# A change to a kernel

A Trainium2 kernel in Tile. Each change is traced through the code before it is run; then its result is given, and at the end why.

## The kernel

This version passes the check below.

~~~python
from contextlib import ExitStack
import concourse.bass as bass
import concourse.tile as tile
from concourse.ap import dram_disjoint_views
from concourse import mybir
from concourse.masks import make_identity
from concourse._compat import with_exitstack
F32 = mybir.dt.float32
U32 = mybir.dt.uint32
BF16 = mybir.dt.bfloat16
AF = mybir.ActivationFunctionType
ALU = mybir.AluOpType
AX = mybir.AxisListType
PSUM = bass.MemoryType.PSUM
DRAM = bass.MemoryType.DRAM
P = 128
TOPK = 4
PER = P - 2
BIG = float(2**23)
@with_exitstack
def kernel_body(
    ctx: ExitStack,
    tc: tile.TileContext,
    x: bass.AP,
    adjT: bass.AP,
    l0_w1: bass.AP,
    l0_b1: bass.AP,
    l0_w2: bass.AP,
    l0_b2: bass.AP,
    l1_w: bass.AP,
    l1_a: bass.AP,
    l2_ws: bass.AP,
    l2_wn: bass.AP,
    l3_k: bass.AP,
    l3_b: bass.AP,
    out: bass.AP,
):
    nc = tc.nc
    N, D = x.shape
    assert D == P
    T = -(-N // P)
    TAIL = N - (T - 1) * P
    KBS = [(k0, min(512, N - k0)) for k0 in range(0, N, 512)]
    NKB = len(KBS)
    GROUPS = [(t, min(t + 4, T)) for t in range(0, T, 4)]
    L0_RES = 5
    TAIL_RES = 6
    def width(t):
        return TAIL if t == T - 1 else P
    def cols(t):
        return slice(t * P, t * P + width(t))
    consts = ctx.enter_context(tc.tile_pool(name="consts", bufs=1))
    keep = ctx.enter_context(tc.tile_pool(name="keep", bufs=1))
    small = ctx.enter_context(tc.tile_pool(name="small", bufs=2))
    lay = ctx.enter_context(tc.tile_pool(name="lay", bufs=1))
    big = ctx.enter_context(tc.tile_pool(name="big", bufs=4))
    dram = ctx.enter_context(tc.tile_pool(name="dram", bufs=1, space=DRAM))
    ps_s = ctx.enter_context(tc.tile_pool(name="ps_s", bufs=2, space=PSUM))
    ps_a = ctx.enter_context(tc.tile_pool(name="ps_a", bufs=1, space=PSUM))
    ident = consts.tile([P, P], F32, name="ident")
    make_identity(nc, ident)
    ones = consts.tile([P, P], F32, name="ones")
    nc.vector.memset(ones, 1.0)
    ln_eps = consts.tile([P, 1], F32, name="ln_eps")
    nc.vector.memset(ln_eps, 1e-5)
    d2_eps = consts.tile([P, 1], F32, name="d2_eps")
    nc.vector.memset(d2_eps, 1e-10)
    xs = keep.tile([P, T, D], F32, name="xs")
    nc.vector.memset(xs[:, T - 1, :], 0.0)
    nc.scalar.dma_start(xs[:, : T - 1, :], x[: (T - 1) * P, :].rearrange("(t p) f -> p t f", p=P))
    nc.scalar.dma_start(xs[:TAIL, T - 1, :], x[(T - 1) * P :, :])
    def load_w(name, w):
        t = consts.tile([P, P], F32, name=name)
        nc.scalar.dma_start(t, w)
        return t
    def load_b(name, b):
        t = consts.tile([P, P], F32, name=name)
        nc.scalar.dma_start(t, bass.AP(tensor=b.tensor, offset=b.offset, ap=[[0, P], [1, P]]))
        return t
    w1, w2 = load_w("w1", l0_w1), load_w("w2", l0_w2)
    wg = load_w("wg", l1_w)
    ws, wn = load_w("ws", l2_ws), load_w("wn", l2_wn)
    w3 = load_w("w3", l3_k)
    b1, b2, b3 = load_b("b1", l0_b1), load_b("b2", l0_b2), load_b("b3", l3_b)
    a_nat = consts.tile([P, 2], F32, name="a_nat")
    with nc.allow_non_contiguous_dma(reason="256 elements"):
        nc.scalar.dma_start(
            a_nat, bass.AP(tensor=l1_a.tensor, offset=l1_a.offset, ap=[[1, P], [P, 2]])
        )
    ident_b = consts.tile([P, P], BF16, name="ident_b")
    nc.vector.tensor_copy(ident_b, ident)
    ones_b = consts.tile([P, P], BF16, name="ones_b")
    nc.vector.memset(ones_b, 1.0)
    node_id = consts.tile([P, T], F32, name="node_id")
    nc.gpsimd.iota(node_id, [[P, T]], base=0, channel_multiplier=1, allow_small_or_imprecise_dtypes=True)
    behind = consts.tile([P, T], F32, name="behind")
    nc.gpsimd.iota(behind[:, : T - 1], [[-P, T - 1]], base=N - P, channel_multiplier=0, allow_small_or_imprecise_dtypes=True)
    nc.vector.memset(behind[:, T - 1 :], 0.0)
    starts = consts.tile([P, T - 1], F32, name="starts")
    nc.gpsimd.iota(starts, [[PER, T - 1]], base=PER, channel_multiplier=0, allow_small_or_imprecise_dtypes=True)
    forty = consts.tile([P, 1], F32, name="forty")
    nc.vector.memset(forty, 40.0)
    zero = consts.tile([P, 2 * T], F32, name="zero")
    nc.vector.memset(zero, 0.0)
    tri = consts.tile([P, P], BF16, name="tri")
    nc.gpsimd.affine_select(
        out=tri, in_=ones_b, pattern=[[-1, P]], compare_op=ALU.is_ge, fill=0.0, base=0, channel_multiplier=1
    )
    pick = ident[:, 0:2]
    one_b = ones_b[:, 0:1]
    order_d = dram.tile([P * T, 2], F32, name="order_d")
    nowhere = consts.tile([P, T, 2], F32, name="nowhere")
    nc.vector.memset(nowhere[:, :, 0:1], 1e6)
    nc.vector.memset(nowhere[:, :, 1:2], -1e5)
    nc.scalar.dma_start(order_d.rearrange("(p t) c -> p t c", t=T), nowhere)
    LAST = -(-(N - (T - 1) * PER + 3) // 16) * 16
    HALF = KBS[NKB // 2][0]
    table = dram.tile([P * (T - 1) + LAST, N + 1], F32, name="table")
    turn = [0]
    def evacuate(dst, src):
        turn[0] ^= 1
        if turn[0]:
            nc.vector.tensor_copy(dst, src)
        else:
            nc.scalar.copy(dst, src)
    def pin(ins):
        return tc.keep_in_program_order(ins)
    def acc(b):
        return ps_a.tile([P, 512], F32, name=f"acc{b}")
    def span(g):
        return slice(GROUPS[g][0] * P, min(GROUPS[g][1] * P, N))
    def layernorm_relu(dst, g):
        t0, t1 = GROUPS[g]
        n = t1 - t0
        st = small.tile([P, 4, 6], F32, name="ln_st")
        mv = small.tile([P, 4, 2], F32, name="ln_mv")
        rs = small.tile([P, 4], F32, name="ln_rs")
        for t in range(t0, t1):
            nc.vector.bn_stats(st[:, t - t0, :], xs[:, t, :])
            nc.vector.bn_aggr(mv[:, t - t0, :], st[:, t - t0, :])
        root = nc.scalar.activation(rs[:, :n], mv[:, :n, 1], AF.Sqrt, bias=ln_eps)
        nc.vector.reciprocal(rs[:, :n], rs[:, :n])
        nm = small.tile([P, 4], F32, name="ln_nm")
        nc.vector.scalar_tensor_tensor(
            nm[:, :n], mv[:, :n, 0], -1.0, rs[:, :n], op0=ALU.mult, op1=ALU.mult
        )
        for t in range(t0, t1):
            o = t - t0
            nc.scalar.activation(
                dst[:, t, :],
                xs[:, t, :],
                AF.Relu,
                scale=rs[:, o : o + 1],
                bias=nm[:, o : o + 1],
            )
        return root
    def scale_nodes(dst, src, v, t0, t1):
        nc.vector.tensor_tensor(
            dst[:, t0:t1, :],
            src[:, t0:t1, :],
            v[:, t0:t1, None].to_broadcast([P, t1 - t0, D]),
            ALU.mult,
        )
    def inv_sqrt(name, v):
        r = small.tile([P, T], F32, name=name + "_s")
        nc.scalar.activation(r, v, AF.Sqrt)
        d = keep.tile([P, T], F32, name=name)
        nc.vector.reciprocal(d, r)
        return d
    def transposed(dst, src, g, copy=evacuate):
        t0, t1 = GROUPS[g]
        p = ps_s.tile([P, 512], F32, name="ps")
        for t in range(t0, t1):
            o = (t - t0) * P
            nc.tensor.transpose(
                p[:, o : o + width(t)], src[: width(t), t, :], ident[: width(t), : width(t)]
            )
        copy(dst[:, span(g)], p[:, : span(g).stop - span(g).start])
    def node_product(srcT, w, g, use, behind=False):
        t0, t1 = GROUPS[g]
        p = ps_s.tile([P, 4, P], F32, name="ps")
        for t in range(t0, t1):
            if w is None:
                nc.tensor.transpose(p[: width(t), t - t0, :], srcT[:, cols(t)], ident)
            else:
                mm = nc.tensor.matmul(
                    p[: width(t), t - t0, :], srcT[:, cols(t)], w, start=True, stop=True
                )
                if behind and t == t0:
                    pin(mm)
        for t in range(t0, t1):
            use(t, p[: width(t), t - t0, :])
    resident = {}
    pools = {}
    def chunk(i):
        if i in resident:
            return resident[i]
        if i >= T - pools["n"]:
            c = resident[i] = pools["res"].tile([P, N + 1], F32, name=f"res{i}")
        else:
            c = big.tile([P, N + 1], F32, name="chunk", tag="big")
        pin(nc.sync.dma_start(c[: width(i), :N], adjT[i * P : i * P + width(i), :]))
        return c
    def aggregate(y, done, more=None, kept=0):
        out = [acc(b) for b in range(NKB)]
        last = T - pools["n"]
        def product(i, b):
            k0, n = KBS[b]
            w = width(i)
            nc.tensor.matmul(
                out[b][:, :n],
                y[:w, i, :],
                chunk(i)[:w, k0 : k0 + n],
                start=(i == 0),
                stop=(i == T - 1),
            )
        for i in range(last):
            if more is not None:
                more(i)
            resident[i] = chunk(i)
            for b in range(NKB):
                product(i, b)
            if i < last - kept:
                del resident[i]
            if i % 2 and last + i // 2 < T:
                chunk(last + i // 2)
        if more is not None:
            for i in range(last, T):
                more(i)
        for b in range(NKB):
            for i in range(last, T):
                product(i, b)
            if b:
                done(b - 1, out)
        done(NKB - 1, out)
    NG = len(GROUPS)
    degs = keep.tile([P, T], F32, name="degs")
    nc.vector.memset(degs, 1.0)
    rows_open = ExitStack()
    res_rows = rows_open.enter_context(tc.tile_pool(name="rows", bufs=1))
    pools.update(res=res_rows, n=L0_RES)
    l0 = ExitStack()
    res = l0.enter_context(tc.tile_pool(name="l0_res", bufs=1))
    sums = [ps_s.tile([P, 512], F32, name="ps") for _ in range(2)]
    h0 = lay.tile([P, T, D], F32, name="h0", tag="Z")
    h0T = lay.tile([P, N], F32, name="h0T", tag="T")
    y1 = lay.tile([P, T, D], F32, name="y1", tag="Y")
    hw2 = lay.tile([P, T, D], F32, name="hw2", tag="H")
    nc.vector.memset(y1[:, T - 1, :], 0.0)
    nc.vector.memset(hw2[:, T - 1, :], 0.0)
    def weighted(g, part):
        t0, t1 = GROUPS[g]
        if part == 0:
            p = acc(g % 2)
            for t in range(t0, t1):
                o = (t - t0) * P
                mm = nc.tensor.transpose(
                    p[:, o : o + width(t)], h0[: width(t), t, :], ident[: width(t), : width(t)]
                )
                if t == t0:
                    pin(mm)
            nc.scalar.copy(h0T[:, span(g)], p[:, : span(g).stop - span(g).start])
            return
        dst, w = ((y1, w1), (hw2, w2))[part - 1]
        p = acc(2 * part + g % 2)
        for t in range(t0, t1):
            o = (t - t0) * P
            mm = nc.tensor.matmul(
                p[: width(t), o : o + P], h0T[:, cols(t)], w, start=True, stop=True
            )
            if t == t0:
                pin(mm)
        for a, e, n in ((t0, min(t1, T - 1), P), (max(t0, T - 1), t1, TAIL)):
            if a < e:
                (nc.scalar.copy, nc.vector.tensor_copy)[part - 1](
                    dst[:n, a:e, :],
                    p[:n, (a - t0) * P : (e - t0) * P].rearrange("p (t f) -> p t f", f=P),
                )
    for g in range(NG):
        layernorm_relu(h0, g)
    for i in range(T):
        c = chunk(i)
        w = width(i)
        if 3 <= i < 3 + 3 * NG:
            weighted((i - 3) // 3, i % 3)
        for b, (k0, n) in enumerate(KBS):
            g = 32 * (b % 4)
            nc.tensor.matmul(
                sums[b // 4][g : g + 32, :n],
                ones[:w, :32],
                c[:w, k0 : k0 + n],
                start=(i == 0),
                stop=(i == T - 1),
            )
    sum_rows = lay.tile([P, 1024], F32, name="sum_rows", tag="U")
    for half, p0, p1 in ((0, 0, 128), (1, 0, 32 * (NKB - 5)), (1, 32 * (NKB - 5), 32 * (NKB - 4))):
        n = KBS[4 * half + p0 // 32][1]
        evacuate(sum_rows[p0:p1, 512 * half : 512 * half + n], sums[half][p0:p1, :n])
    pd = [acc(j) for j in range(4)]
    for b, (t0, t1) in enumerate(GROUPS):
        j = b % 4
        for t in range(t0, t1):
            o = 512 * (b // 4) + P * (t % 4)
            nc.tensor.matmul(
                pd[j][: width(t), t : t + 1],
                sum_rows[32 * j : 32 * j + 1, o : o + width(t)],
                ones[32 * j : 32 * j + 1, :1],
                start=True,
                stop=True,
            )
    for b, (t0, t1) in enumerate(GROUPS):
        e = min(t1, T - 1)
        evacuate(degs[:, t0:e], pd[b % 4][:, t0:e])
    evacuate(degs[:TAIL, T - 1 :], pd[(NG - 1) % 4][:TAIL, T - 1 : T])
    dinv = inv_sqrt("dinv", degs)
    nc.gpsimd.tensor_tensor(xs, xs, b2[:, None, :].to_broadcast([P, T, D]), ALU.add)
    for t0, t1 in GROUPS:
        scale_nodes(y1, y1, dinv, t0, t1)
    uT = lay.tile([P, N], F32, name="u1T", tag="U")
    z = lay.tile([P, T, D], F32, name="z", tag="Z")
    zT = lay.tile([P, N], F32, name="zT", tag="T")
    sq = keep.tile([P, T, 1], F32, name="sq")
    parts = res.tile([P, T, 3], BF16, name="parts")
    rest = res.tile([P, T, 2], F32, name="rest")
    sq_rows = res.tile([3, N], BF16, name="sq_rows")
    nc.vector.memset(z[:, T - 1, :], 0.0)
    def make_z(t, p):
        w = width(t)
        nc.vector.scalar_tensor_tensor(
            z[:w, t, :], p, dinv[:w, t : t + 1], b1[:w, :], op0=ALU.mult, op1=ALU.add
        )
    def to_z(g, s1):
        t0, t1 = GROUPS[g]
        k0, n = KBS[g]
        evacuate(uT[:, k0 : k0 + n], s1[g][:, :n])
        node_product(uT, None, g, make_z)
        zv = z[:, t0:t1, :]
        nc.vector.scalar_tensor_tensor(zv, zv, 0.1, zv, op0=ALU.mult, op1=ALU.max)
        for t in range(t0, t1):
            junk = small.tile([P, D], F32, name="junk")
            nc.scalar.activation(junk, z[:, t, :], AF.Square, accum_out=sq[:, t, :])
        transposed(zT, z, g)
        r0, r1, r2 = sq[:, t0:t1, :], rest[:, t0:t1, 0:1], rest[:, t0:t1, 1:2]
        b0, b1_, b2_ = (parts[:, t0:t1, c : c + 1] for c in range(3))
        nc.vector.tensor_scalar(b0, r0, -0.5, None, op0=ALU.mult)
        nc.vector.scalar_tensor_tensor(r1, r0, -0.5, b0, op0=ALU.mult, op1=ALU.subtract)
        nc.vector.tensor_copy(b1_, r1)
        nc.vector.tensor_tensor(r2, r1, b1_, ALU.subtract)
        nc.vector.tensor_copy(b2_, r2)
        p = ps_s.tile([P, 512], F32, name="ps")
        for t in range(t0, t1):
            o = (t - t0) * P
            w = width(t)
            nc.tensor.matmul(
                p[:3, o : o + w], parts[:w, t, :], ident_b[:w, :w], start=True, stop=True
            )
        evacuate(sq_rows[:, span(g)], p[:3, : span(g).stop - span(g).start])
    aggregate(y1, to_z)
    wgT = consts.tile([P, P], F32, name="wgT")
    wga = consts.tile([P, 2], F32, name="wga")
    rep = consts.tile([P, P], F32, name="rep")
    wrow = consts.tile([P, P], F32, name="wrow")
    p = ps_s.tile([P, 512], F32, name="ps")
    pin(nc.tensor.transpose(p[:, :P], wg, ident))
    nc.vector.tensor_copy(wgT, p[:, :P])
    p = ps_s.tile([P, 512], F32, name="ps")
    nc.tensor.matmul(p[:, :2], wgT, a_nat, start=True, stop=True)
    nc.vector.tensor_copy(wga, p[:, :2])
    nc.vector.tensor_scalar(rep, ones, wga[:, 1:2], None, op0=ALU.mult)
    nc.tensor.matmul(
        p[:, P : 2 * P], wga[:, 1:2].to_broadcast([P, P]), ident, start=True, stop=True
    )
    nc.vector.tensor_copy(wrow, p[:, P : 2 * P])
    top_v = res.tile([P, T, 8], F32, name="top_v")
    top_i = res.tile([P, T, 8], U32, name="top_i")
    strips = []
    nc.vector.memset(top_v[:, T - 1, :], 0.0)
    for t in range(T):
        w = width(t)
        s = big.tile([P, N + 1], F32, name="strip", tag="big")[:, :N]
        zz = [acc(b) for b in range(NKB)]
        for b, (k0, n) in enumerate(KBS):
            mm = nc.tensor.matmul(
                zz[b][:w, :n], zT[:, cols(t)], zT[:, k0 : k0 + n], start=True, stop=False
            )
            if t == 1 and b == 0:
                pin(mm)
        for b, (k0, n) in enumerate(KBS):
            nc.tensor.matmul(
                zz[b][:w, :n], ones_b[:3, :w], sq_rows[:, k0 : k0 + n], start=False, stop=True
            )
            nc.scalar.copy(s[:w, k0 : k0 + n], zz[b][:w, :n])
        strips.append(s)
        nc.vector.max(top_v[:w, t, :], s[:w, :])
        if t < T - 2:
            nc.vector.max_index(top_i[:w, t, :], top_v[:w, t, :], s[:w, :])
    near_u = res.tile([P, T, TOPK], U32, name="near_u")
    near_t = small.tile([P, T, TOPK], U32, name="near_t")
    def row_numbers(w, t0, t1):
        i, q, u = (v[:w, t0:t1, :TOPK] for v in (top_i, near_t, near_u))
        nc.vector.tensor_scalar(q, i, 7, None, op0=ALU.logical_shift_right)
        nc.vector.tensor_scalar(u, i, 127, None, op0=ALU.bitwise_and)
        nc.vector.scalar_tensor_tensor(u, u, float(T), q, op0=ALU.mult, op1=ALU.add)
    def find_last(t):
        w = width(t)
        pin(nc.vector.max_index(top_i[:w, t, :], top_v[:w, t, :], strips[t][:w, :]))
    sim = res.tile([P, T, TOPK], F32, name="sim")
    pin(
        nc.vector.scalar_tensor_tensor(
            sim, top_v[:, :, :TOPK], -2.0, sq.to_broadcast([P, T, TOPK]), op0=ALU.mult, op1=ALU.add
        )
    )
    pin(nc.vector.tensor_scalar(sim, sim, 0.0, None, op0=ALU.max))
    nc.scalar.activation(sim, sim, AF.Sqrt, bias=d2_eps)
    nc.scalar.activation(sim, sim, AF.Exp, scale=-0.5)
    find_last(T - 2)
    row_numbers(P, 0, T - 1)
    deg2 = small.tile([P, T, 1], F32, name="deg2")
    pin(nc.vector.tensor_reduce(deg2, sim, AX.X, ALU.add))
    deg2s = small.tile([P, T], F32, name="deg2s")
    pin(nc.vector.tensor_tensor(deg2s, deg2[:, :, 0], degs, ALU.add))
    dinv2 = inv_sqrt("dinv2", deg2s)
    y2 = lay.tile([P, T, D], F32, name="y2", tag="Y")
    ydr = dram.tile([P * T, D], F32, name="ydr")
    for i in range(2):
        resident[i] = chunk(i)
    for t0, t1 in ((0, T // 2), (T // 2, T)):
        for t in range(t0, t1):
            if t % 2:
                nc.scalar.mul(y2[:, t, :], hw2[:, t, :], dinv2[:, t : t + 1])
            else:
                nc.vector.tensor_scalar(
                    y2[:, t, :], hw2[:, t, :], dinv2[:, t : t + 1], None, op0=ALU.mult
                )
        pin(
            nc.sync.dma_start(
                ydr.rearrange("(p t) f -> p t f", t=T)[:, t0:t1, :], y2[:, t0:t1, :]
            )
        )
    find_last(T - 1)
    row_numbers(TAIL, T - 1, T)
    simd = res.tile([P, T, TOPK], F32, name="simd")
    nc.vector.tensor_tensor(
        simd, sim, dinv2[:, :, None].to_broadcast([P, T, TOPK]), ALU.mult
    )
    def add_near(t, late=False):
        w = width(t)
        for k in range(TOPK):
            g = res.tile([P, D], F32, name="gath", bufs=24)
            nc.gpsimd.indirect_dma_start(
                out=g[:w, :],
                out_offset=None,
                in_=ydr[:, :],
                in_offset=bass.IndirectOffsetOnAxis(ap=near_u[:w, t, k : k + 1], axis=0),
            )
            term = nc.vector.scalar_tensor_tensor(
                xs[:w, t, :],
                g[:w, :],
                simd[:w, t, k : k + 1],
                xs[:w, t, :],
                op0=ALU.mult,
                op1=ALU.add,
            )
            if late and k == 0:
                pin(term)
    def vec(name, n=T, dt=F32):
        return keep.tile([P, n], dt, name=name)
    u2T = lay.tile([P, N], F32, name="u2T", tag="U")
    h1 = lay.tile([P, T, D], F32, name="h1", tag="H")
    hT = lay.tile([P, N], F32, name="h1T", tag="T")
    row_all = lay.tile([P, N], F32, name="row_all", tag="Z")
    r_nat, c_nat = vec("r_nat"), vec("c_nat")
    nc.vector.memset(r_nat[:, T - 1 :], -1e30)
    nc.vector.memset(c_nat[:, T - 1 :], -1e30)
    def add_l0(t, p):
        w = width(t)
        nc.vector.scalar_tensor_tensor(
            xs[:w, t, :], p, dinv2[:w, t : t + 1], xs[:w, t, :], op0=ALU.mult, op1=ALU.add
        )
    def to_x1(g, s2):
        k0, n = KBS[g]
        nc.scalar.copy(u2T[:, k0 : k0 + n], s2[g][:, :n])
        node_product(u2T, None, g, add_l0)
    own = keep.tile([P, T, P], BF16, name="own")
    r_ps = []
    def terms(g):
        t0, t1 = GROUPS[g]
        k0, n = KBS[g]
        if not r_ps:
            r_ps.append(acc(0))
        transposed(hT, h1, g, nc.scalar.copy)
        p = ps_s.tile([P, 512], F32, name="ps")
        nc.tensor.matmul(p[:, :n], rep, hT[:, k0 : k0 + n], start=True, stop=True)
        nc.scalar.copy(row_all[:, k0 : k0 + n], p[:, :n])
        for t in range(t0, t1):
            nc.tensor.transpose(
                r_ps[0][: width(t), t : t + 1], row_all[:1, cols(t)], ident[:1, :1]
            )
        nc.vector.tensor_copy(r_nat[:, t0:t1], r_ps[0][:, t0:t1])
    def last_terms(g):
        t0, t1 = GROUPS[g]
        k0, n = KBS[g]
        prod = res.tile([P, 4, D], F32, name="prod")
        nc.vector.tensor_tensor(
            prod[:, : t1 - t0, :],
            h1[:, t0:t1, :],
            wrow[:, None, :].to_broadcast([P, t1 - t0, D]),
            ALU.mult,
        )
        e = min(t1, T - 1)
        nc.vector.tensor_reduce(r_nat[:, t0:e], prod[:, : e - t0, :], AX.X, ALU.add)
        if e < t1:
            nc.vector.tensor_reduce(
                r_nat[:TAIL, e:t1], prod[:TAIL, e - t0 : t1 - t0, :], AX.X, ALU.add
            )
        p = ps_s.tile([P, 512], F32, name="ps")
        for t in range(t0, t1):
            w = width(t)
            o = (t - t0) * P
            nc.tensor.transpose(
                p[:, o : o + w], r_nat[:w, t : t + 1].to_broadcast([w, P]), ident[:w, :w]
            )
        return nc.scalar.copy(row_all[:, k0 : k0 + n], p[:, :n])
    c_ps = []
    def column_terms(g):
        if not c_ps:
            c_ps.append(acc(1))
        for t in range(*GROUPS[g]):
            pin(
                nc.tensor.matmul(
                    c_ps[0][: width(t), t : t + 1], hT[:, cols(t)], wga[:, 0:1], start=True, stop=True
                )
            )
    def own_tiles(g, pool):
        t0, t1 = GROUPS[g]
        for c0, c1, w in ((t0, min(t1, T - 1), P), (max(t0, T - 1), t1, TAIL)):
            n = c1 - c0
            if n <= 0:
                continue
            rows_ = row_all[:w, c0 * P : c0 * P + n * w].rearrange("p (t f) -> p t f", f=w)
            mine = r_nat[:w, c0:c1, None].to_broadcast([w, n, w])
            eq = pool.tile([P, 4, P], BF16, name="eq", tag="spare")[:w, :n, :w]
            pin(nc.vector.tensor_tensor(eq, rows_, mine, ALU.is_equal))
            nc.vector.tensor_tensor(
                eq, eq, tri[:w, None, :w].to_broadcast([w, n, w]), ALU.mult
            )
            o = own[:w, c0:c1, :w]
            nc.vector.tensor_tensor(o, rows_, mine, ALU.is_le)
            nc.vector.tensor_tensor(o, o, eq, ALU.subtract)
    late = {0: (15,), 1: (16,), 2: (17,), 3: (18, 19), 4: ()}
    def done_l0(g, s2):
        to_x1(g, s2)
        if g < NG - 1:
            layernorm_relu(h1, g)
            for t in late[g]:
                add_near(t, late=True)
        if 1 <= g < NG - 1:
            terms(g - 1)
        if g == NG - 1:
            last_terms(g - 1)
        if g > 2:
            column_terms(g - 3)
        if g in (2, 3):
            own_tiles(g - 2, res)
    for t in range(15):
        add_near(t)
    aggregate(y2, done_l0, kept=4)
    transposed(hT, h1, NG - 2, nc.scalar.copy)
    column_terms(NG - 3)
    for t in range(GROUPS[-1][0], T):
        add_near(t, late=True)
    layernorm_relu(h1, NG - 1)
    last_row = last_terms(NG - 1)
    transposed(hT, h1, NG - 1, nc.scalar.copy)
    column_terms(NG - 2)
    with tc.issue_after(last_row.ins):
        tables = nc.scalar.preload_act_table_set("natural_log_exp_and_others")
    l0.close()
    l1 = ExitStack()
    flags = l1.enter_context(tc.tile_pool(name="l1_flags", bufs=3))
    spare = l1.enter_context(tc.tile_pool(name="l1_spare", bufs=1))
    row_turn = [0]
    def rowtile(name):
        i = row_turn[0]
        row_turn[0] = (i + 1) % L0_RES
        return res_rows.tile([P, N + 1], F32, name=name, tag=f"res{T - L0_RES + i}")
    cnt, cn = (acc(2), acc(3)), (acc(4), acc(5))
    def node_max(name, v, p):
        hi = small.tile([P, 1], F32, name="hi_n")
        nc.vector.tensor_reduce(hi, v, AX.X, ALU.max)
        nc.tensor.matmul(p, hi.to_broadcast([P, P]), ident, start=True, stop=True)
        top = vec(name, 1)
        nc.vector.tensor_reduce(top, p, AX.X, ALU.max)
        return top
    rmax = node_max("rmax", r_nat, r_ps[0][:, 256:384])
    r_n = vec("r_n")
    nc.vector.tensor_scalar(r_n, r_nat, rmax, None, op0=ALU.subtract)
    w_n = vec("w_n")
    with tc.issue_after(tables.ins):
        nc.scalar.activation(w_n, r_n, AF.Exp, scale=0.01)
    pay = keep.tile([P, T, 2], F32, name="pay")
    nc.vector.tensor_copy(pay[:, :, 0], node_id)
    nc.vector.tensor_copy(pay[:, :, 1], r_n)
    later = vec("later")
    nc.vector.memset(later[:, T - 1 :], 0.0)
    to_u = vec("to_u", dt=U32)
    seen = lay.tile([P, N], BF16, name="seen", tag="H")
    apart = dram_disjoint_views(order_d[:, :], T)
    tot = [ps_s.tile([P, 512], F32, name="ps") for _ in range(2)]
    QUARTER = N // 4
    SPLIT = QUARTER // 2
    assert N % 4 == 0
    def place(t):
        w = width(t)
        rt = r_nat[:w, t : t + 1]
        a, e = t * P, t * P + w
        def count(mask, c0, c1, first):
            b = c0 // 512
            g = 32 * (b % 4)
            nc.tensor.matmul(
                cnt[b // 4][g : g + 32, c0 - 512 * b : c1 - 512 * b],
                ones_b[:w, :32],
                mask,
                start=(t == 0 and first),
                stop=(c1 == e and c1 in (512 * b + 512, N)),
            )
        count(own[:w, t, :w], a, e, True)
        if e < N:
            mk = flags.tile([P, N], BF16, name="mask")
            if t in (2, 6):
                nc.vector.tensor_scalar(
                    mk[:w, e:],
                    row_all[:w, e:],
                    rt,
                    0.0,
                    op0=ALU.is_le,
                    op1=ALU.add,
                    accum_out=later[:w, t : t + 1],
                )
            else:
                nc.vector.tensor_scalar(mk[:w, e:], row_all[:w, e:], rt, None, op0=ALU.is_le)
                nc.scalar.activation(
                    seen[:w, e:], mk[:w, e:], AF.Copy, accum_out=later[:w, t : t + 1]
                )
            for b, (k0, n) in enumerate(KBS):
                c0, c1 = max(e, k0), k0 + n
                if c0 < c1:
                    count(mk[:w, c0:c1], c0, c1, k0 > a)
    def places_of(b):
        t0, t1 = GROUPS[b]
        n = KBS[b][1]
        g = 32 * (b % 4)
        mine = spare.tile([P, 512], F32, name="mine", bufs=2)
        nc.vector.tensor_copy(mine[g : g + 1, :n], cnt[b // 4][g : g + 1, :n])
        for t in range(t0, t1):
            w = width(t)
            o = (t - t0) * P
            nc.tensor.matmul(
                cn[b % 2][:w, t : t + 1],
                mine[g : g + 1, o : o + w],
                ones[g : g + 1, :1],
                start=True,
                stop=True,
            )
        nc.vector.tensor_tensor(
            later[:, t0:t1], behind[:, t0:t1], later[:, t0:t1], ALU.subtract
        )
        for c0, c1, w in ((t0, min(t1, T - 1), P), (max(t0, T - 1), t1, TAIL)):
            if c0 < c1:
                nc.vector.tensor_tensor(
                    to_u[:w, c0:c1], cn[b % 2][:w, c0:c1], later[:w, c0:c1], ALU.add
                )
        for t in range(t0, t1):
            w = width(t)
            nc.gpsimd.indirect_dma_start(
                out=apart[t],
                out_offset=bass.IndirectOffsetOnAxis(ap=to_u[:w, t : t + 1], axis=0),
                in_=pay[:w, t, :],
                in_offset=None,
            )
    here = sorted(resident)
    todo = here + [t for t in range(T) if t not in resident]
    assert len(here) == 4 + L0_RES
    def total_chunk(t, n):
        if t in resident:
            return resident.pop(t)
        if n < 2:
            c = lay.tile([P, N], F32, name="chunk" + "YU"[n], tag="YU"[n])
        elif n < 6:
            c = big.tile([P, N + 1], F32, name="chunk", tag="big")
        else:
            c = rowtile("chunk")
        w = width(t)
        pin(nc.sync.dma_start(c[:w, :N], adjT[t * P : t * P + w, :]))
        return c
    def total(x_):
        t = todo[x_]
        w = width(t)
        c = early.pop(t, None) or total_chunk(t, x_ - len(here))
        for half in range(2):
            for g in range(4):
                k0 = QUARTER * g + SPLIT * half
                n = (SPLIT, QUARTER - SPLIT)[half]
                nc.tensor.matmul(
                    tot[half][32 * g : 32 * g + 32, :n],
                    w_n[:w, t : t + 1].to_broadcast([w, 32]),
                    c[:w, k0 : k0 + n],
                    start=(x_ == 0),
                    stop=(x_ == T - 1),
                )
    early = {todo[len(here) + n]: total_chunk(todo[len(here) + n], n) for n in range(2)}
    def node_terms():
        column_terms(NG - 1)
        nc.vector.tensor_copy(c_nat[:, : T - 1], c_ps[0][:, : T - 1])
        nc.vector.tensor_copy(c_nat[:TAIL, T - 1 :], c_ps[0][:TAIL, T - 1 : T])
        cmax = node_max("cmax", c_nat, c_ps[0][:, 384:512])
        nc.vector.tensor_scalar(cmx, cmax, rmax, -1.0, op0=ALU.add, op1=ALU.mult)
        c_n = vec("c_n")
        nc.vector.tensor_scalar(c_n, c_nat, rmax, None, op0=ALU.add)
        nc.vector.tensor_scalar(hb, c_n, 0.0, -0.495, op0=ALU.max, op1=ALU.mult)
        nc.scalar.activation(s_n, c_n, AF.Exp, scale=0.99)
        nc.scalar.activation(sig, hb, AF.Exp)
    cmx = vec("cmx", 1)
    s_n, sig, hb = vec("s_n"), vec("sig"), vec("hb")
    done = 0
    for t in range(T):
        place(t)
        if t % 4 == 3 or t == T - 1:
            places_of(t // 4)
        if t in (2, 5, 8, 11):
            own_tiles(2 + t // 3, spare)
        if t == 14:
            node_terms()
        if 1 <= t <= len(here) + 2 or t % 2 == 0 and t:
            total(done)
            done += 1
    moving = []
    def row_place():
        m = big.tile([P, N + 1], F32, name="mov", tag="big")
        moving.append(m)
        return m
    first = row_place()
    pin(nc.vector.memset(first[0:1, :N], 0.0))
    nc.vector.memset(first[:, N : N + 1], 0.0)
    nc.vector.memset(first[0:1, N : N + 1], 1.0)
    for x_ in range(done, T):
        total(x_)
    assert not resident
    sg = lay.tile([P, N], BF16, name="sg", tag="H")
    signs = vec("signs")
    nc.vector.memset(signs[:, T - 1 :], 0.0)
    def signs_of(t):
        w = width(t)
        pin(
            nc.scalar.activation(
                sg[:w, :],
                row_all[:w, :],
                AF.Sign,
                bias=c_nat[:w, t : t + 1],
                accum_out=signs[:w, t : t + 1],
            )
        )
    for t in range(4):
        signs_of(t)
    def places(q, n):
        ge = spare.tile([P, T, n, T - 1], F32, name="ge", tag="spare")
        nc.vector.tensor_tensor(
            ge,
            q[:, :, :, None].to_broadcast([P, T, n, T - 1]),
            starts[:, None, None, :].to_broadcast([P, T, n, T - 1]),
            ALU.is_ge,
        )
        qt = small.tile([P, T, n], F32, name="qt")
        nc.vector.tensor_reduce(qt, ge, AX.X, ALU.add)
        return qt
    srtT = keep.tile([T, P, 2], F32, name="srtT")
    nc.vector.memset(srtT[:, :2, 0:1], 1e6)
    nc.vector.memset(srtT[:, :2, 1:2], -1e5)
    nc.gpsimd.dma_start(srtT[:, 2:, :], order_d[: T * PER, :].rearrange("(t f) c -> t f c", f=PER))
    p = acc(0)
    pin(nc.tensor.transpose(p[:PER, :T], srtT[:, 2:, 0], ident[:T, :T]))
    pin(nc.tensor.transpose(p[:, T : 2 * T], srtT[:, :, 1], ident[:T, :T]))
    src_u, rs = vec("src_u", dt=U32), vec("rs")
    nc.vector.tensor_copy(src_u[:PER, :], p[:PER, :T])
    nc.vector.tensor_copy(rs, p[:, T : 2 * T])
    def fetch(t):
        m = moving[t] if t < len(moving) else row_place()
        if t:
            pin(nc.vector.memset(m[:, N : N + 1], 0.0))
        nc.gpsimd.indirect_dma_start(
            out=m[2:, :N],
            out_offset=None,
            in_=adjT[:, :],
            in_offset=bass.IndirectOffsetOnAxis(ap=src_u[:PER, t : t + 1], axis=0),
            bounds_check=N - 1,
            oob_is_err=False,
        )
    tots = spare.tile([P, QUARTER], F32, name="tots", tag="spare")
    for half in range(2):
        x0 = tots[:, SPLIT * half : (SPLIT, QUARTER)[half]]
        nc.scalar.copy(x0, tot[half][:, : x0.shape[1]])
        nc.vector.scalar_tensor_tensor(x0, x0, 0.0, x0, op0=ALU.is_equal, op1=ALU.add)
    for g in range(4):
        (nc.scalar, nc.sync)[g % 2].dma_start(
            first[1:2, QUARTER * g : QUARTER * (g + 1)], tots[32 * g : 32 * g + 1, :]
        )
    for t in range(3):
        fetch(t)
    wk = vec("wk")
    nc.vector.scalar_tensor_tensor(wk, degs, 0.0, w_n, op0=ALU.not_equal, op1=ALU.mult)
    pw, nw, kn = vec("pw"), vec("nw"), vec("kn")
    nc.scalar.activation(pw, rs, AF.Exp)
    nc.scalar.activation(nw, rs, AF.Exp, scale=0.01)
    nc.vector.tensor_scalar(kn, rs, cmx, None, op0=ALU.max)
    nc.scalar.activation(kn, kn, AF.Exp, scale=-0.99)
    nc.vector.tensor_scalar(pw, pw, pick[:, 0:1], None, op0=ALU.add)
    nc.vector.tensor_scalar(nw, nw, -1.0, pick[:, 1:2], op0=ALU.mult, op1=ALU.add)
    wt = lay.tile([P, T, P], F32, name="wt", tag="U")
    nc.vector.tensor_copy(wt[:, :, 0], pw)
    nc.vector.tensor_copy(wt[:, :, 1], nw)
    for t0, t1 in GROUPS:
        p = acc(1 + t0 // 4 % 5)
        for t in range(t0, t1):
            o = (t - t0) * P
            mm = nc.tensor.matmul(
                p[:, o : o + P],
                kn[:, t : t + 1].to_broadcast([P, P]),
                ident,
                start=True,
                stop=True,
            )
            if t == t0:
                pin(mm)
        for t in range(t0, t1):
            o = (t - t0) * P
            nc.scalar.activation(
                wt[:, t, 2:],
                p[:, o + 2 : o + P],
                AF.Relu,
                scale=pw[:, t : t + 1],
                bias=nw[:, t : t + 1],
            )
    xw = lay.tile([P, T, D], F32, name="xw", tag="Y")
    def keep_xw(t, p):
        nc.vector.tensor_copy(xw[: width(t), t, :], p)
    q = keep.tile([P, T, 2], F32, name="q")
    hi_u, lo_u = vec("hi_u", dt=U32), vec("lo_u", dt=U32)
    def row_places():
        nc.vector.tensor_scalar(q[:, :, 0], signs, 0.5, N / 2 - 0.25, op0=ALU.mult, op1=ALU.add)
        nc.vector.tensor_scalar(q[:, :, 0], q[:, :, 0], BIG, None, op0=ALU.add)
        nc.vector.tensor_scalar(q[:, :, 0], q[:, :, 0], -BIG, None, op0=ALU.add)
        nc.vector.tensor_scalar(q[:, :, 1], q[:, :, 0], -1.0, None, op0=ALU.add)
        qt = places(q, 2)
        nc.vector.scalar_tensor_tensor(q, qt, 2.0, q, op0=ALU.mult, op1=ALU.add)
        nc.vector.tensor_scalar(hi_u, q[:, :, 0], 2.0, None, op0=ALU.add)
        nc.vector.tensor_scalar(lo_u, q[:, :, 1], 2.0, None, op0=ALU.add)
    EKBS = KBS[:-1] + [(KBS[-1][0], KBS[-1][1] + 1)]
    nc.sync.dma_start(table[:2, :], moving[0][:2, :])
    for t in range(T):
        if t + 3 < T:
            fetch(t + 3)
        o = rowtile("knots")
        for b, (k0, n) in enumerate(EKBS):
            p = acc(b)
            nc.tensor.matmul(
                p[:, :n], wt[:, t, :], moving[t][:, k0 : k0 + n], start=True, stop=True
            )
            if t < T - 1:
                nc.vector.tensor_copy(moving[t + 1][:2, k0 : k0 + n], p[:2, :n])
            (nc.vector.tensor_copy if b in (2, 5) else nc.scalar.copy)(o[:, k0 : k0 + n], p[:, :n])
        if t + 4 < T:
            signs_of(t + 4)
        if t == T - 3:
            row_places()
        if t % 3 == 2 and t // 3 < NG:
            node_product(hT, wg, t // 3, keep_xw, behind=True)
        s0 = 0 if t else 2
        if t < T - 1:
            nc.sync.dma_start(table[t * P + s0 : (t + 1) * P, :], o[s0:, :])
    for c in (slice(0, HALF), slice(HALF, N + 1)):
        nc.sync.dma_start(table[(T - 1) * P : (T - 1) * P + LAST, c], o[:LAST, c])
    pin(nc.vector.tensor_scalar(row_all, row_all, rmax, 0.99, op0=ALU.subtract, op1=ALU.mult))
    pin(nc.scalar.activation(row_all, row_all, AF.Exp, bias=forty))
    inv_s, hb40 = vec("inv_s"), vec("hb40")
    nc.scalar.activation(inv_s, hb, AF.Exp, scale=2.0, bias=forty)
    nc.vector.tensor_scalar(hb40, hb, -1.0, -40.0, op0=ALU.mult, op1=ALU.add)
    l1.close()
    rows_open.close()
    pools.clear()
    l1 = ExitStack()
    fin = l1.enter_context(tc.tile_pool(name="l1_fin", bufs=1))
    py = [acc(b) for b in range(NKB)]
    rows, factors = {}, {}
    def fetch_rows(t):
        w = width(t)
        lo = big.tile([P, N + 1], F32, name="lo", tag="big")
        hi = fin.tile([P, N + 1], F32, name="hi", bufs=6)
        for dst, idx in ((lo, lo_u), (hi, hi_u)):
            nc.gpsimd.indirect_dma_start(
                out=dst[:w, :],
                out_offset=None,
                in_=table[:, :],
                in_offset=bass.IndirectOffsetOnAxis(ap=idx[:w, t : t + 1], axis=0),
            )
        rows[t] = lo, hi
    def interpolation(ts):
        n = len(ts)
        v = small.tile([P, 2, 5], F32, name="lam", bufs=3)
        if width(ts[-1]) < P:
            nc.vector.memset(v, 1.0)
        d, up, lam, kap = (v[:, :n, c : c + 1] for c in range(4))
        for x_, t in enumerate(ts):
            w = width(t)
            lo, hi = rows[t]
            e_lo, e_hi = lo[:w, N : N + 1], hi[:w, N : N + 1]
            pin(
                nc.vector.tensor_scalar(
                    v[:w, x_, 0:1], e_hi, e_lo, 1e-37, op0=ALU.subtract, op1=ALU.max
                )
            )
            nc.vector.tensor_tensor(v[:w, x_, 1:2], s_n[:w, t : t + 1], e_lo, ALU.subtract)
            factors[t] = v[:w, x_, 3:4], v[:w, x_, 4:5]
        nc.vector.reciprocal(d, d)
        nc.vector.tensor_tensor(lam, up, d, ALU.mult)
        nc.vector.tensor_scalar(lam, lam, 1e-25, 1.0, op0=ALU.max, op1=ALU.min)
        nc.vector.reciprocal(kap, lam)
        pin(nc.vector.tensor_scalar(kap, kap, -1.0, None, op0=ALU.add))
        for x_, t in enumerate(ts):
            nc.scalar.mul(v[:, x_, 4:5], v[:, x_, 2:3], sig[:, t : t + 1])
    def parts_of(t):
        return [slice(0, HALF), slice(HALF, N)] if t < 1 or t >= T - 2 else [slice(0, N)]
    def divided(t):
        w = width(t)
        lo, hi = rows[t]
        kap, sc = factors[t]
        for c in parts_of(t):
            num = hi[:w, c]
            pin(
                nc.vector.scalar_tensor_tensor(
                    num, lo[:w, c], kap, num, op0=ALU.mult, op1=ALU.add
                )
            )
            nc.scalar.activation(num, num, AF.Ln, scale=sc)
            nc.scalar.activation(num, num, AF.Exp, scale=-1.0, bias=hb40[:w, t : t + 1])
    def weighed(t):
        w = width(t)
        att = rows[t][1]
        for c in parts_of(t):
            pin(
                nc.vector.scalar_tensor_tensor(
                    att[:w, c],
                    row_all[:w, c],
                    inv_s[:w, t : t + 1],
                    att[:w, c],
                    op0=ALU.max,
                    op1=ALU.mult,
                )
            )
        for b, (k0, n) in enumerate(KBS):
            nc.tensor.matmul(
                py[b][:, :n],
                xw[:w, t, :],
                att[:w, k0 : k0 + n],
                start=(t == 0),
                stop=(t == T - 1),
            )
    sets = [(t,) for t in range(4)] + [(t, t + 1) for t in range(4, T, 2)]
    for ts in sets:
        for t in ts:
            fetch_rows(t)
        interpolation(ts)
        for t in ts:
            divided(t)
            if t:
                weighed(t - 1)
    weighed(T - 1)
    l1.close()
    tl = ctx.enter_context(ExitStack())
    pools.update(res=tl.enter_context(tc.tile_pool(name="t_res", bufs=1)), n=TAIL_RES)
    yT = lay.tile([P, N], F32, name="yT", tag="U")
    attended = lay.tile([P, T, D], F32, name="attended", tag="Y")
    for b, (k0, n) in enumerate(KBS):
        evacuate(yT[:, k0 : k0 + n], py[b][:, :n])
    def attend(t, p):
        w = width(t)
        nc.vector.tensor_scalar(attended[:w, t, :], p, wk[:w, t : t + 1], None, op0=ALU.mult)
    def ahead(step, lead):
        def more(i):
            if i == 0:
                for g in range(min(lead + 1, NG)):
                    step(g)
            elif i % 4 == 0 and i // 4 + lead < NG:
                step(i // 4 + lead)
        return more
    rdeg = keep.tile([P, T], F32, name="rdeg")
    nc.vector.tensor_scalar(rdeg, degs, 1.0, None, op0=ALU.max)
    nc.vector.reciprocal(rdeg, rdeg)
    u3T = lay.tile([P, N], F32, name="u3T", tag="U")
    h2 = lay.tile([P, T, D], F32, name="h2", tag="H")
    h2T = lay.tile([P, N], F32, name="h2T", tag="T")
    def add_x(t, p):
        w = width(t)
        nc.vector.tensor_tensor(xs[:w, t, :], p, xs[:w, t, :], ALU.add)
    def to_h2(g, s3):
        k0, n = KBS[g]
        evacuate(u3T[:, k0 : k0 + n], s3[g][:, :n])
        node_product(u3T, None, g, add_x)
        layernorm_relu(h2, g)
    aggregate(attended, to_h2, ahead(lambda g: node_product(yT, None, g, attend), 1))
    def own(i):
        if i % 2 == 0 and 4 <= i < 4 + 2 * NG:
            g = (i - 4) // 2
            transposed(h2T, h2, g)
            node_product(h2T, ws, g, add_x)
    u4T = lay.tile([P, N], F32, name="u4T", tag="U")
    h3 = lay.tile([P, T, D], F32, name="h3", tag="Y")
    def add_l2(t, p):
        w = width(t)
        nc.vector.scalar_tensor_tensor(
            xs[:w, t, :], p, rdeg[:w, t : t + 1], xs[:w, t, :], op0=ALU.mult, op1=ALU.add
        )
    def to_h3(g, s4):
        k0, n = KBS[g]
        evacuate(u4T[:, k0 : k0 + n], s4[g][:, :n])
        node_product(u4T, wn, g, add_l2)
        layernorm_relu(h3, g)
    aggregate(h2, to_h3, own)
    u5T = lay.tile([P, N], F32, name="u5T", tag="Z")
    def add_l3(t, p):
        w = width(t)
        r = small.tile([P, D], F32, name="l3")
        nc.vector.tensor_tensor(r[:w, :], p, b3[:w, :], ALU.add)
        nc.vector.scalar_tensor_tensor(
            xs[:w, t, :], r[:w, :], 0.0, xs[:w, t, :], op0=ALU.max, op1=ALU.add
        )
        if t == T - 1:
            nc.sync.dma_start(out[t * P :, :], xs[:w, t, :])
        if t % 4 == 3 or t == T - 2:
            t0 = t - t % 4
            nc.sync.dma_start(
                out[t0 * P : (t + 1) * P, :].rearrange("(t p) f -> p t f", p=P),
                xs[:, t0 : t + 1, :],
            )
    def to_out(g, s5):
        k0, n = KBS[g]
        evacuate(u5T[:, k0 : k0 + n], s5[g][:, :n])
        node_product(u5T, w3, g, add_l3)
    aggregate(h3, to_out)
_INS = [
    "x",
    "adj",
    "L0_gnn_W1",
    "L0_gnn_b1",
    "L0_gnn_W2",
    "L0_gnn_b2",
    "L1_gnn_W",
    "L1_gnn_a",
    "L2_gnn_W_self",
    "L2_gnn_W_neigh",
    "L3_gnn_kernel",
    "L3_gnn_bias",
]
def kernel(**inputs):
    import numpy as _np
    import concourse.bacc as _bacc
    import concourse.tile as _tile
    from concourse import mybir as _mybir
    from concourse.bass_utils import run_bass_kernel_spmd as _run
    nc = _bacc.Bacc("TRN2", target_bir_lowering=False, num_devices=1)
    arrays, args = {}, []
    for name in _INS:
        a = _np.asarray(inputs[name])
        a = _np.ascontiguousarray(a.T if name == "adj" else a)
        arrays[f"in_{name}_dram"] = a
        args.append(
            nc.dram_tensor(
                f"in_{name}_dram", a.shape, _mybir.dt.from_np(a.dtype), kind="ExternalInput"
            ).ap()
        )
    o = nc.dram_tensor(
        "out_0_dram", tuple(inputs["x"].shape), _mybir.dt.float32, kind="ExternalOutput"
    ).ap()
    with _tile.TileContext(nc) as tc:
        kernel_body(tc, *args, o)
    r = _run(nc, [arrays], core_ids=[0])
    return r.results[0]["out_0_dram"]
~~~

## The check

Each version is built for the chip and then run in the instruction-level simulator with its race detector on. The run must end, and the outputs must be finite and agree with the reference within bounds. A version can fail by a data race, a semaphore race, a deadlock, NaN or inf, wrong values, a read of memory that it has not written, or a refusal by the build. The simulator fills memory that was never written with NaN and refuses most reads of bytes that still belong to an earlier tile. Tile gives a tile its slot at its first write; tiles of one tag take their slots in the order in which the code first writes them, while other ready work may be reordered; a deadlock over slots is found when the kernel is built. The race detector takes semaphore waits and drains, with what follows from them, as order. Queue order serves between TensorE's matmuls and transposes, except in the row-tile case below; on another engine it does not order a compute instruction's write after an earlier compute instruction's read, whatever the distance. It also counts as data races, when nothing orders them, two engines on one PSUM bank and 32-partition quadrant, reads included; two matmuls from different row tiles of one tiling mode into one bank and quadrant; and two Pool instructions in which different Q7 cores both read or both write the same 16 partitions, the cores being counted from each operand's start partition. A wait on an engine's compute instruction covers its earlier compute instructions. Most reads of SBUF or PSUM bytes last written under another tensor's name are refused, padding included.

## Change 1, to the kernel above

~~~diff
--- before.py
+++ after.py
@@ -57,6 +57,25 @@
     dram = ctx.enter_context(tc.tile_pool(name="dram", bufs=1, space=DRAM))
     ps_s = ctx.enter_context(tc.tile_pool(name="ps_s", bufs=2, space=PSUM))
     ps_a = ctx.enter_context(tc.tile_pool(name="ps_a", bufs=1, space=PSUM))
+    def pin(ins):
+        return tc.keep_in_program_order(ins)
+    resident = {}
+    pools = {}
+    def chunk(i):
+        if i in resident:
+            return resident[i]
+        if i >= T - pools["n"]:
+            c = resident[i] = pools["res"].tile([P, N + 1], F32, name=f"res{i}")
+        else:
+            c = big.tile([P, N + 1], F32, name="chunk", tag="big")
+        pin(nc.sync.dma_start(c[: width(i), :N], adjT[i * P : i * P + width(i), :]))
+        return c
+    rows_open = ExitStack()
+    res_rows = rows_open.enter_context(tc.tile_pool(name="rows", bufs=1))
+    pools.update(res=res_rows, n=L0_RES)
+    FIRST = 4
+    for i in range(FIRST):
+        resident[i] = chunk(i)
     ident = consts.tile([P, P], F32, name="ident")
     make_identity(nc, ident)
     ones = consts.tile([P, P], F32, name="ones")
@@ -71,11 +90,11 @@
     nc.scalar.dma_start(xs[:TAIL, T - 1, :], x[(T - 1) * P :, :])
     def load_w(name, w):
         t = consts.tile([P, P], F32, name=name)
-        nc.scalar.dma_start(t, w)
+        nc.gpsimd.dma_start(t, w)
         return t
     def load_b(name, b):
         t = consts.tile([P, P], F32, name=name)
-        nc.scalar.dma_start(t, bass.AP(tensor=b.tensor, offset=b.offset, ap=[[0, P], [1, P]]))
+        nc.gpsimd.dma_start(t, bass.AP(tensor=b.tensor, offset=b.offset, ap=[[0, P], [1, P]]))
         return t
     w1, w2 = load_w("w1", l0_w1), load_w("w2", l0_w2)
     wg = load_w("wg", l1_w)
@@ -84,7 +103,7 @@
     b1, b2, b3 = load_b("b1", l0_b1), load_b("b2", l0_b2), load_b("b3", l3_b)
     a_nat = consts.tile([P, 2], F32, name="a_nat")
     with nc.allow_non_contiguous_dma(reason="256 elements"):
-        nc.scalar.dma_start(
+        nc.gpsimd.dma_start(
             a_nat, bass.AP(tensor=l1_a.tensor, offset=l1_a.offset, ap=[[1, P], [P, 2]])
         )
     ident_b = consts.tile([P, P], BF16, name="ident_b")
@@ -112,7 +131,7 @@
     nowhere = consts.tile([P, T, 2], F32, name="nowhere")
     nc.vector.memset(nowhere[:, :, 0:1], 1e6)
     nc.vector.memset(nowhere[:, :, 1:2], -1e5)
-    nc.scalar.dma_start(order_d.rearrange("(p t) c -> p t c", t=T), nowhere)
+    nc.gpsimd.dma_start(order_d.rearrange("(p t) c -> p t c", t=T), nowhere)
     LAST = -(-(N - (T - 1) * PER + 3) // 16) * 16
     HALF = KBS[NKB // 2][0]
     table = dram.tile([P * (T - 1) + LAST, N + 1], F32, name="table")
@@ -123,8 +142,6 @@
             nc.vector.tensor_copy(dst, src)
         else:
             nc.scalar.copy(dst, src)
-    def pin(ins):
-        return tc.keep_in_program_order(ins)
     def acc(b):
         return ps_a.tile([P, 512], F32, name=f"acc{b}")
     def span(g):
@@ -190,17 +207,6 @@
                     pin(mm)
         for t in range(t0, t1):
             use(t, p[: width(t), t - t0, :])
-    resident = {}
-    pools = {}
-    def chunk(i):
-        if i in resident:
-            return resident[i]
-        if i >= T - pools["n"]:
-            c = resident[i] = pools["res"].tile([P, N + 1], F32, name=f"res{i}")
-        else:
-            c = big.tile([P, N + 1], F32, name="chunk", tag="big")
-        pin(nc.sync.dma_start(c[: width(i), :N], adjT[i * P : i * P + width(i), :]))
-        return c
     def aggregate(y, done, more=None, kept=0):
         out = [acc(b) for b in range(NKB)]
         last = T - pools["n"]
@@ -236,9 +242,6 @@
     NG = len(GROUPS)
     degs = keep.tile([P, T], F32, name="degs")
     nc.vector.memset(degs, 1.0)
-    rows_open = ExitStack()
-    res_rows = rows_open.enter_context(tc.tile_pool(name="rows", bufs=1))
-    pools.update(res=res_rows, n=L0_RES)
     l0 = ExitStack()
     res = l0.enter_context(tc.tile_pool(name="l0_res", bufs=1))
     sums = [ps_s.tile([P, 512], F32, name="ps") for _ in range(2)]
@@ -292,26 +295,30 @@
                 start=(i == 0),
                 stop=(i == T - 1),
             )
+        if i < FIRST:
+            del resident[i]
     sum_rows = lay.tile([P, 1024], F32, name="sum_rows", tag="U")
     for half, p0, p1 in ((0, 0, 128), (1, 0, 32 * (NKB - 5)), (1, 32 * (NKB - 5), 32 * (NKB - 4))):
         n = KBS[4 * half + p0 // 32][1]
         evacuate(sum_rows[p0:p1, 512 * half : 512 * half + n], sums[half][p0:p1, :n])
-    pd = [acc(j) for j in range(4)]
-    for b, (t0, t1) in enumerate(GROUPS):
-        j = b % 4
-        for t in range(t0, t1):
-            o = 512 * (b // 4) + P * (t % 4)
-            nc.tensor.matmul(
-                pd[j][: width(t), t : t + 1],
-                sum_rows[32 * j : 32 * j + 1, o : o + width(t)],
-                ones[32 * j : 32 * j + 1, :1],
-                start=True,
-                stop=True,
-            )
-    for b, (t0, t1) in enumerate(GROUPS):
-        e = min(t1, T - 1)
-        evacuate(degs[:, t0:e], pd[b % 4][:, t0:e])
-    evacuate(degs[:TAIL, T - 1 :], pd[(NG - 1) % 4][:TAIL, T - 1 : T])
+    for g0, g1 in [(0, 4)] + [(b, b + 1) for b in range(4, NKB)]:
+        pd = acc(max(g0 - 3, 0))
+        r0, r1 = 32 * (g0 % 4), 32 * (g0 % 4 + g1 - g0)
+        e = min(4 * g1, T)
+        for c in range(min(4, e - 4 * g0)):
+            w = min(width(4 * b + c) for b in range(g0, g1))
+            o = 512 * (g0 // 4) + P * c
+            nc.tensor.transpose(
+                pd[:w, P * c : P * c + r1 - r0], sum_rows[r0:r1, o : o + w], ident[r0:r1, r0:r1]
+            )
+        pv = pd.rearrange("p (c g r) -> p g c r", c=4, g=4)[:, : g1 - g0, :, 0]
+        m = min(e, T - 1) - 4 * g0
+        nc.vector.tensor_copy(
+            degs[:, 4 * g0 : 4 * g0 + m].rearrange("p (g c) -> p g c", g=g1 - g0),
+            pv[:, :, : m // (g1 - g0)],
+        )
+        if e == T:
+            nc.vector.tensor_copy(degs[:TAIL, T - 1 :], pd[:TAIL, P * m : P * m + 1])
     dinv = inv_sqrt("dinv", degs)
     nc.gpsimd.tensor_tensor(xs, xs, b2[:, None, :].to_broadcast([P, T, D]), ALU.add)
     for t0, t1 in GROUPS:
~~~

### Trace

1. The hunks, in order.
- `pin`, `chunk`, `resident`, `pools` and pool `rows` move to the top; four loads of `adjT` rows go into tag `big` (bufs=4) first.
- `load_w`, `load_b`, `a_nat` and the `order_d` fill move from the ScalarE queue to the GpSimd queue.
- Three deletions of the old definitions.
- `del resident[i]` for i < 4 in the degree loop.
- The degree block becomes transposes of `sum_rows` into `acc(...)`, then VectorE copies into `degs`.

2. Sizes. N is not printed. `own_tiles(2 + t // 3)` for t in 2, 5, 8, 11 reaches group 5, `late` has keys 0 to 4, and the evacuation uses `32 * (NKB - 5)`. So NG = NKB = 6 and T is 21 to 24. `sets` ends with `(t, t + 1) for t in range(4, T, 2)`, so T is even: 22 or 24. `a, e = t * P, t * P + w` and N % 4 == 0 allow N = 3000, giving T = 24, TAIL = 56, last block n = 440. Both T are run below.

3. Early chunks. For i = 0..3, `i >= T - pools["n"]` is false (threshold 19 or 17), so each takes a `big` slot: four tiles in four slots. In the degree loop `chunk(0)` returns the resident tile, the matmuls read it, and the entry is deleted. At i = 4 a new `big` tile waits for the release of chunk 0, whose readers need only `ones` and `sums`. Does that close a cycle? `ones` is a VectorE memset that needs no `big` slot, so the release arrives. After the loop `resident` holds only the last five chunks, which is what `aggregate` and the later `len(here) == 4 + L0_RES` count on. `width` and `T` are defined above the new block.

4. Pool order. `rows` is still opened after `ps_a` and before `l0_res`; `consts` tiles are declared later in pools already open. Closing runs `l0.close()`, `l1.close()`, `rows_open.close()`, still nested. No tile is added or enlarged.

5. GpSimd DMAs. All are fp32 to fp32 plain copies. `load_b` repeats its source with step 0 over 128 partitions, which the Trainium skill, "DMA: Bandwidth & Descriptors", allows for a source. `a_nat` is 256 single-element runs, a small descriptor count. The `order_d` fill reads `nowhere` after its two memsets and precedes the scatters through `apart`; these are tracked accesses whose waits Tile emits on the new queue. Neighbours on the Pool engine are `make_identity`, three `iota` and `affine_select`, whose operands and mutual order do not change; the DMAs write tiles those instructions do not touch.

6. What `sum_rows` holds. Half 0: partitions 0:128, columns 0:512, quadrant j holding 32 copies of block j's sums. Half 1 with NKB = 6: partitions 0:32, n = `KBS[4][1]` = 512, columns 512:1024; partitions 32:64, n = `KBS[5][1]`, columns 512:952 for N = 3000.

7. Trip (0, 4). `pd = acc(0)`, r0 = 0, r1 = 128, e = 16, c = 0..3, w = 128. Each transpose reads `sum_rows[0:128, 128c : 128c+128]` with `ident[0:128, 0:128]` and writes `pd[:, 128c : 128c+128]`, so `pd[p, 128c + r] = sum_rows[r, 128c + p]`. All 512 columns fill one bank. The view splits the column as c·128 + g·32 + r with r = 0, so `pv[p, g, c] = sum_rows[32g, 128c + p]`, the sum for node 512g + 128c + p, which is tile 4g + c. m = 16, and `degs[:, 0:16]` as `(g c)` with g = 4 indexes 4g + c; `m // 4` = 4 keeps all c. The indices agree.

8. Trip (4, 5). `pd = acc(1)`, r0 = 0, r1 = 32, e = 20, w = 128, o = 512 + 128c. The input is [32, 128], the identity `ident[0:32, 0:32]`, the output `pd[:128, 128c : 128c+32]`. `pv[:, :1, :, 0]` reads columns 0, 128, 256, 384, each written on all 128 partitions. m = 4, so `degs[:, 16:20]` gets block 4's sums. The unwritten columns 32:128 of each group are not addressed.

9. Trip (5, 6), T = 24. `pd = acc(2)`, r0 = 32, r1 = 64, e = 24, c = 0..3, w = 128, 128, 128, 56. The last read is columns 896:952, the end of what step 6 wrote. `ident[32:64, 32:64]` is an identity block starting at partition 32, the same start as `sum_rows[32:64]`; the Trainium skill, "TensorE: Matmul & The Clock Gate", requires the row tile to match the operands' start partition at 0/32/64/96, and 32 does. The output starts at partition 0. m = 23 − 20 = 3, so the first copy reads columns 0, 128, 256 into `degs[:, 20:23]`. The second reads `pd[:56, 384:385]`, written by c = 3 on partitions 0:56. For T = 22: e = 22, c = 0, 1, m = 1, tail at column 128, again written. Rows TAIL:128 of the last `degs` column keep the memset's 1.0.

10. PSUM banks. Can two row tiles meet in one bank? Trip (4, 5) uses row tile 0 into acc1, trip (5, 6) row tile 32 into acc2, trip (0, 4) the full array into acc0: one row tile per bank. Each slot's previous tile, from `weighted` (acc0 and acc1 for part 0, acc2 for part 1), is released after its ScalarE copy, and the new tile waits for that release. The only reader of each `pd` is VectorE, after all four transposes. The next `aggregate` takes acc0..2 after these copies release them. Several complete transposes in one bank clear bits, not data, as the Trainium skill, "PSUM — Partial Sum Buffer", states, so earlier columns survive.

11. Removed block. Its `evacuate` calls numbered NG + 1 = 7, so the parity of `turn` flips for all later calls. Each later `evacuate` swaps VectorE for ScalarE or the reverse. Could this put two engines on one bank unordered? Each call reads its own `ps` or `acc` tile, and Tile serialises same-bank pairs of two engines within a tensor; the destinations are fp32, or bf16 `sq_rows` in SBUF, legal from either engine. The waits that vanish ordered only the old `pd` and `degs` accesses; `inv_sqrt` now waits on the three or four VectorE copies. acc3 is simply no longer used here. An fp32 transpose passes the values through, so `degs` holds the same sums.

12. Weighing. No fault followed from any step. The riskiest new access is the transpose of `sum_rows[32:64, 896:952]` with the strided read of acc2; it is closed by `w = min(width(4 * b + c) ...)`, which stops at the written columns, and by `m = min(e, T - 1) - 4 * g0`, which keeps the short column out of the 128-partition copy. The remaining risk is a builder check on the partition-32 transpose, whose lines are not printed. The version is expected to pass.

Verdict before the run: it passes the check (chance of passing: 85 in 100).

### Result

The version passed the check.

## Why change 1 passed

A near version failed with a data race:

~~~text
PsumBankConflict: PSUM bank conflict (core 0): PE WRITE(acc1_545) and the earlier PE WRITE(acc1_545) both use PSUM bank 5, partitions 0-31, and nothing orders them: the earlier instruction is PE instruction #204 and engine PE is only synchronized with PE instructions through #202. PSUM collision: two Tensor Engine matmuls from different row tiles (stationary operands at SBUF partitions 0 and 32, tiling mode 32x128) write the same PSUM bank quadrant (partitions 0-127 and 0-19) without ordering. The PE array runs different row tiles of one tiling mode concurrently; on trn2 this is NRT error 1004 (PSUM_COLLISION) at 4 or more fp32 columns per matmul and silently wrong sums at 1-2 columns.
[cut]
~~~

From that version to this one:

~~~diff
--- before.py
+++ after.py
@@ -302,29 +302,22 @@
         n = KBS[4 * half + p0 // 32][1]
         evacuate(sum_rows[p0:p1, 512 * half : 512 * half + n], sums[half][p0:p1, :n])
-    pd = [acc(half) for half in range(2)]
-    for half, groups in ((0, 4), (1, NG - 4)):
-        for c in range(4):
-            o = 512 * half + P * c
-            g0 = 0
-            while g0 < groups:
-                g1, w = g0, min(P, max(0, N - 512 * (4 * half + g0) - P * c))
-                while g1 < groups and min(P, max(0, N - 512 * (4 * half + g1) - P * c)) == w:
-                    g1 += 1
-                if w:
-                    r0, r1 = 32 * g0, 32 * g1
-                    nc.tensor.transpose(
-                        pd[half][:w, P * c + r0 : P * c + r1],
-                        sum_rows[r0:r1, o : o + w],
-                        ident[r0:r1, r0:r1],
-                    )
-                g0 = g1
-    for half, groups in ((0, 4), (1, (T - 1) // 4 - 4)):
+    for g0, g1 in [(0, 4)] + [(b, b + 1) for b in range(4, NKB)]:
+        pd = acc(max(g0 - 3, 0))
+        r0, r1 = 32 * (g0 % 4), 32 * (g0 % 4 + g1 - g0)
+        e = min(4 * g1, T)
+        for c in range(min(4, e - 4 * g0)):
+            w = min(width(4 * b + c) for b in range(g0, g1))
+            o = 512 * (g0 // 4) + P * c
+            nc.tensor.transpose(
+                pd[:w, P * c : P * c + r1 - r0], sum_rows[r0:r1, o : o + w], ident[r0:r1, r0:r1]
+            )
+        pv = pd.rearrange("p (c g r) -> p g c r", c=4, g=4)[:, : g1 - g0, :, 0]
+        m = min(e, T - 1) - 4 * g0
         nc.vector.tensor_copy(
-            degs[:, 16 * half : 16 * half + 4 * groups].rearrange("p (g c) -> p g c", c=4),
-            pd[half].rearrange("p (c g r) -> p g c r", c=4, g=4)[:, :groups, :, 0],
-        )
-    for t in range((T - 1) // 4 * 4, T):
-        j = P * (t % 4) + 32 * (t // 4 - 4)
-        nc.vector.tensor_copy(degs[: width(t), t : t + 1], pd[1][: width(t), j : j + 1])
+            degs[:, 4 * g0 : 4 * g0 + m].rearrange("p (g c) -> p g c", g=g1 - g0),
+            pv[:, :, : m // (g1 - g0)],
+        )
+        if e == T:
+            nc.vector.tensor_copy(degs[:TAIL, T - 1 :], pd[:TAIL, P * m : P * m + 1])
     dinv = inv_sqrt("dinv", degs)
     nc.gpsimd.tensor_tensor(xs, xs, b2[:, None, :].to_broadcast([P, T, D]), ALU.add)
~~~

The most exposed place is the degree block, where transposes of `sum_rows` that start at different partitions write PSUM. The rule comes from the message and from the Trainium skill, "PSUM — Partial Sum Buffer", which agree: TensorE writes from different row tiles of one tiling mode into one bank and quadrant collide, and queue order does not separate them.

The near version had `pd = [acc(half) for half in range(2)]`, so blocks 4 and 5 both wrote `acc1`. Where their widths differed, the `while` loop split them into `sum_rows[0:32]` and `sum_rows[32:64]`. That matches the message: tile `acc1_545`, operands at partitions 0 and 32, mode 32x128, outputs on partitions 0-127 and 0-19. The short output is likely the tail tile. That gives TAIL = 20 and, with even T, N = 21·128 + 20 = 2708 or 23·128 + 20 = 2964.

Here `pd = acc(max(g0 - 3, 0))` sends trips (0, 4), (4, 5) and (5, 6) to acc0, acc1 and acc2. `r0, r1` are fixed within a trip, so each tile sees one row tile. Two live tiles do not share a bank. The earlier kernel kept the same rule through `pd[j]` with `j = b % 4`. This version on the chip: not run.

The trace in hindsight. Step 10 decided it: one row tile per `acc` tile, the point on which the near version failed. Step 12 ranked the tail read as riskiest instead; the near run points to the bank split.

Step 2's example "N = 3000, giving T = 24, TAIL = 56" was a guess, since N is not printed. The message's partitions 0-19 make TAIL = 20 likely. The width 56 in step 9 and the column end 952 in steps 6, 9 and 12 rested on that guess, but the argument holds for both T. Two counts were loose: the "all four transposes" of step 10 are two in trip (5, 6) when T = 22, and the "three or four VectorE copies" of step 11 are four for either T. The result settles the doubt about the builder accepting the partition-32 transpose.

To carry over. When a change merges or regroups matmuls or transposes whose SBUF operands start at different 32-partition offsets, list for each PSUM tile the row tiles that write it, including the splits that a short tail forces. Two row tiles of one tiling mode must not write one bank and quadrant without an explicit order.
